# A change to a kernel

A Trainium2 kernel in raw Bass. Each change is traced through the code before it is run; then its result is given, and at the end why.

## The inputs

The reference program's inputs, by name, type and shape:

~~~text
x: float32 [2, 512, 1024]
ctx_4096: float32 [2, 1024, 1024]
L0_attn_Wqkv: float32 [1024, 768]
L0_attn_bqkv: float32 [768]
L0_attn_Wo: float32 [256, 1024]
L0_attn_bo: float32 [1024]
L0_xattn_x1_scale: float32 [1]
L0_xattn_x1_zp: float32 [1]
L0_xattn_x2_scale: float32 [1]
L0_xattn_x2_zp: float32 [1]
L0_ffn_c1_w: float32 [16, 1024]
L0_ffn_c2_w: float32 [3584, 16]
L0_ffn_w1: float32 [3584, 1024]
L0_ffn_w2t: float32 [3584, 1024]
~~~

## The kernel

This version passes the check below. Parts that the changes do not touch are left out, as marked.

~~~python
from contextlib import ExitStack
import concourse.bass as bass
from concourse import mybir
P = 128
F32 = mybir.dt.float32
F32R = mybir.dt.float32r
BF16 = mybir.dt.bfloat16
ALU = mybir.AluOpType
ACT = mybir.ActivationFunctionType
AX = mybir.AxisListType
KB = 1024
BANK = 512
U1_BANK = 5
RING = 6
EPS = 1e-5
ROUND = 12582912.0
QMAX = 255.0
CENTRE = 128.0
def job_order():
    both = lambda kind, a: [(kind, a, 0), (kind, a, 1)]
    jobs = both("T1", 0) + both("T1", 1) + both("T1", 2) + [("V", 0, 0)] + both("T1", 3) + [("V", 0, 1)]
    jobs += [("Q", 0, 0), ("Q", 0, 1)] + both("T1", 4) + [("Q", 0, 2)] + both("T1", 5)
    jobs += [("Q", 0, 3)] + both("T1", 6) + both("T1", 7)
    jobs += [("S", 0, i) for i in range(4)]
    jobs += [("Q", 1, c) for c in range(4)] + both("V", 1)
# ... lines 26 to 35 left out
    jobs += both("T3", 0) + both("T3", 1) + both("XA", 7)
    for t in range(2, 6):
        jobs += both("T3", t)
    jobs += [("U", 0)] + both("T3", 6) + both("T3", 7)
    return jobs
JOBS = job_order()
NJ = len(JOBS)
HIDDEN_0 = [(0, 0), (1, 0), (0, 1), (1, 1), (2, 0), (3, 0), (2, 1), (3, 1)]
HIDDEN = [(0, 0), (0, 1), (1, 0), (1, 1), (2, 0), (3, 0), (2, 1), (3, 1)]
CHAINS = [(0, 0, 2), (0, 2, 2), (0, 4, 4), (1, 0, 4), (1, 4, 2), (1, 6, 2), (2, 0, 4), (2, 4, 2), (2, 6, 2)]
W_ORDER = (2, 0, 1)
HI_KINDS = ("T1", "Q", "V", "PT", "O", "T3")
def nth(*job):
    return JOBS.index(job)
def last_in(b):
    return max(n for n in range(NJ) if n % RING == b)
def nth_hi(*job):
    return sum(j[0] in HI_KINDS for j in JOBS[:nth(*job)])
def nth_chain(rnd, t):
    return next(n for n, (r, first, count) in enumerate(CHAINS) if r == rnd and first <= t < first + count)
def decoder_layer(nc, x_in, ctx_in, wqkv, bqk, bv, wo, bo, s1, z1, s2, z2, c1, c2, w1, w2, out):
    D = x_in.shape[2]
    NT = x_in.shape[0]
    NB = 2
    TB = NT // NB
    KD = D // P
    HD = wqkv.shape[3]
    DC = HD // P
    RANK = c1.shape[2]
    SLOTS = P // RANK
    BLK = 64
    NG = c2.shape[0]
    GH = c2.shape[2]
    GJ = GH // P
    SB = TB * P
    SCALE = 1.0 / 16.0
    assert (D, NT, HD, GH, SB, HD ** 0.5) == (1024, 8, 256, BANK, BANK, 1 / SCALE)
    base = (nc.sbuf_base + 31) // 32 * 32
    def at(name, kb, shape, dt):
        t = nc.alloc_sbuf_tensor_at(name, shape, dt, offset=base + int(kb * KB))
        size = 2 if dt == BF16 else 4
        for d in shape[1:]:
            size *= d
        assert base + int(kb * KB) + size <= nc.sbuf_usable_end, name
        return t
    x = at("x", 0, [P, NT, D], F32)
    xT_hi = [at(f"xT_hi{b}", 32 + 32 * b, [P, KD, SB], F32R) for b in range(NB)]
    xT_lo = [at(f"xT_lo{b}", 48 + 32 * b, [P, KD, SB], F32R) for b in range(NB)]
    W_hi = at("W_hi", 96, [P, 3, KD, HD], F32R)
    W_lo = at("W_lo", 120, [P, 3, KD, HD], F32R)
    W_raw = at("W_raw", 168, [P, 3, KD, HD], F32)
    q_hi, q_lo, k_hi, k_lo, v_hi, v_lo = (
        [at(f"{n}{b}", 144 + 24 * b + 4 * i, [P, TB, HD] if n[0] == "v" else [P, DC, SB], F32R) for b in range(NB)]
        for i, n in enumerate(("q_hi", "q_lo", "k_hi", "k_lo", "v_hi", "v_lo")))
# ... lines 90 to 127 left out
    bv_b = at("bv_b", 204, [P, HD], F32)
    smalls = [205.0]
    def small(name, shape, dt):
        t = at(name, smalls[0], shape, dt)
        size = 2 if dt == BF16 else 4
        for d in shape[1:]:
            size *= d
        smalls[0] += (size + 31) // 32 * 32 / KB
        return t
    id_f = small("id_f", [P, P], F32)
    id_b = small("id_b", [P, P], BF16)
    bqk_s = small("bqk_s", [P, 2 * DC], F32)
    uncentre = small("uncentre", [P, 1], F32)
    stats = small("stats", [P, NT, 12], F32)
    eps = small("eps", [P, 1], F32)
    eps_root = small("eps_root", [P, 1], F32)
    sdev = small("sdev", [P, NT], F32)
    rinv = small("rinv", [P, NT], F32)
    rstd = small("rstd", [P, NT], F32)
    nmr = small("nmr", [P, NT], F32)
    qp = small("qp", [P, 4], F32)
    qd = small("qd", [P, 8], F32)
    inv1, inv2, s12, d1, d2, cs, rb_mul, rb_add = (qd[:, i:i + 1] for i in range(8))
    smax = small("smax", [P, NT], F32)
    nbias = small("nbias", [P, NT], F32)
    qmul = small("qmul", [P, NT], F32)
    qadd = small("qadd", [P, NT], F32)
    psum_row = small("psum_row", [P, NT], F32)
    q1_sum = small("q1_sum", [P, NT], F32)
    pinv = small("pinv", [P, NT], F32)
    rowbias = small("rowbias", [P, NT], F32)
    mslot = small("mslot", [P, 2], F32)
    bmax = small("bmax", [P, GH // BLK], F32)
    cmax = small("cmax", [P, GH // BLK], BF16)
    with ExitStack() as ctx:
        bank = [ctx.enter_context(nc.psum_tensor(f"bank{i}", [P, BANK], F32)) for i in range(8)]
        score_bank = bank[6]
        mv = score_bank[:, 0:2 * NT].rearrange("p (t m) -> p t m", m=2)
        newt, root, rstd_ps, nmr_ps = (score_bank[:, (2 + i) * NT:(3 + i) * NT] for i in range(4))
        u_bank = [bank[nth("U", 0) % RING], bank[U1_BANK]]
        q1T_bank = bank[7][:, :].bitcast(BF16)
        maskT_bank = bank[7][:, 0:BANK // 2].bitcast(BF16)
        def sem(name):
            return ctx.enter_context(nc.semaphore(name))
        x_loaded = [sem(f"x_loaded{t}") for t in range(NT)]
        W_loaded = [[sem(f"W_loaded{i}_{h}") for h in range(2)] for i in range(3)]
        bias_loaded = sem("bias_loaded")
        qp_loaded = sem("qp_loaded")
# ... lines 176 to 186 left out
        mm_done = sem("mm_done")
        hi_done = sem("hi_done")
        bank_free = sem("bank_free")
        vec = sem("vec")
        mv_done = sem("mv_done")
        eps_ready = sem("eps_ready")
        sdev_ready = sem("sdev_ready")
        rstd_ready = sem("rstd_ready")
        normed = sem("normed")
        vbias_added = sem("vbias_added")
        W_hi_done = sem("W_hi_done")
        W_lo_done = sem("W_lo_done")
        bo_added = sem("bo_added")
        nbias_ready = sem("nbias_ready")
        exp_done = sem("exp_done")
        Wo_hi_done = sem("Wo_hi_done")
        Wo_lo_done = sem("Wo_lo_done")
        ctx_scaled = sem("ctx_scaled")
        ctx_rounded = sem("ctx_rounded")
        q2_done = sem("q2_done")
        q1_rounded = sem("q1_rounded")
# ... lines 208 to 223 left out
        c2_done = sem("c2_done")
        score_done = sem("score_done")
        score_read = sem("score_read")
        pick_ready = sem("pick_ready")
        maskT_done = sem("maskT_done")
        maskT_copied = sem("maskT_copied")
        relu_masked = sem("relu_masked")
        h_hi_done = sem("h_hi_done")
        def job_bank(*job):
            return bank[nth(*job) % RING]
        PER = 2 * GJ + 2 * NT
        WSEQ = [("w1", 0), ("w1", 1), ("w2", 0), ("w2", 1), ("w1", 2), ("w2", 2), ("w1", 3), ("w2", 3)]
        NW = len(WSEQ)
        UNIT_BANK = [(0, 1, 4, 5, 2, 3)[u % 6] for u in range(2 * NT)]
        def hidden_nth(g, j, half):
            return g * PER + (NJ + hidden_pos(g, j, half))
        def unit_nth(g, u):
            return g * PER + (NJ + 2 * GJ + u)
        def hidden_pos(g, j, half):
            return (HIDDEN_0 if isinstance(g, int) and g == 0 else HIDDEN).index((j, half))
        def prev_unit_on(b):
            return max(u for u in range(2 * NT) if UNIT_BANK[u] == b)
        block = ctx.enter_context(nc.Block())
        @block.sync
        def _(sp):
            def load_x(*tiles):
                for t in tiles:
                    sp.dma_start(x[:, t, :], x_in[t]).then_inc(x_loaded[t], 16)
            def load_W(i):
                for h in range(2):
                    k = slice(h * KD // 2, (h + 1) * KD // 2)
                    sp.dma_start(W_raw[:, i, k, :], wqkv[i][:, k, :]).then_inc(W_loaded[i][h], 16)
            load_x(0, 1)
            load_W(W_ORDER[0])
            load_x(2, 3)
            for dst, src in ((bqk_s[:, :], bqk), (bv_b[:, :], bv.partition_broadcast(P)),
                             (bo_b[:, :], bo.partition_broadcast(P))):
                sp.dma_start(dst, src).then_inc(bias_loaded, 16)
            load_W(W_ORDER[1])
            load_x(4, 5)
            load_W(W_ORDER[2])
            load_x(6, 7)
            for i, src in enumerate((s1, z1, s2, z2)):
                sp.dma_start(qp[:, i:i + 1], src.partition_broadcast(P)).then_inc(qp_loaded, 16)
            sp.wait_ge(mm_done, nth("T1", 7, 1) + 1)
            for i in range(NB * KD):
                if i >= 4:
                    sp.wait_ge(q2_done, i - 3)
                sp.dma_start(ctx_slot[i % 4], ctx_in[i]).then_inc(ctx_loaded[i % 4], 16)
            def load_w(which, j, g, slot):
                src = w1 if which == "w1" else w2
                sp.dma_start(w_raw[:, slot, :], src[g * GJ + j]).then_inc(w_loaded[slot], 16)
            def load_c2(g):
                for i in range(SLOTS):
                    sp.dma_start(c2_raw[RANK * i:RANK * (i + 1), :], c2[g]).then_inc(c2_loaded, 16)
            sp.wait_ge(mm_done, nth("O", 1, 1) + 1)
            load_w(*WSEQ[0], 0, 0)
            load_w(*WSEQ[1], 0, 1)
            sp.wait_ge(mm_done, nth("WO", 7, 1) + 1)
            sp.dma_start(c1_raw[:, :, :], c1).then_inc(c1_loaded, 16)
            sp.wait_ge(q1_done, NT)
            load_c2(0)
            def group(g, last):
                if not last:
                    sp.wait_ge(c2_done, g + 1)
                    load_c2(g + 1)
                for i in range(NW - 2 if last else NW):
                    sp.wait_ge(w_lo_done, g * NW + (i + 1))
                    which, j = WSEQ[(i + 2) % NW]
                    load_w(which, j, g + 1 if i + 2 >= NW else g, i % 2)
# ... lines 294 to 303 left out
            sp.wait_ge(stored, 16 * (NT + 1))
        @block.gpsimd
        def _(pool):
            nc.gpsimd.memset(id_f[:, :], 0.0).then_inc(ident_zeroed, 1)
            pool.wait_ge(ident_zeroed, 1)
            nc.gpsimd.affine_select(out=id_f[:, :], in_=id_f[:, :], compare_op=ALU.not_equal, fill=1.0,
                                    base=0, pattern=[[-1, P]], channel_multiplier=1).then_inc(ident_ready, 1)
            for n, i in enumerate(W_ORDER):
                for h in range(2):
                    pool.wait_ge(W_hi_done, 2 * n + h + 1)
                    k = slice(h * KD // 2, (h + 1) * KD // 2)
                    nc.gpsimd.tensor_tensor(W_lo[:, i, k, :], W_raw[:, i, k, :], W_hi[:, i, k, :].bitcast(F32),
                                            ALU.subtract).then_inc(W_lo_done, 1)
            pool.wait_ge(bias_loaded, 48)
            for t in range(NT):
                pool.wait_ge(normed, t + 1)
                nc.gpsimd.tensor_tensor(x[:, t, :], x[:, t, :], bo_b[:, :], ALU.add).then_inc(bo_added, 1)
            def sum_q2(b):
                s = q2_sum[:, b, :]
                if b == 0:
                    pool.wait_ge(pairs_added, 1)
                    pool.wait_ge(Wo_lo_done, 1)
                    tiles = [pairs[:, i, :] for i in range(KD // 2)]
                else:
                    pool.wait_ge(q2_done, 2 * KD)
                    tiles = [q2[b][:, i, :] for i in range(KD)]
                add = tiles[0]
                for i in range(1, len(tiles)):
                    if i == len(tiles) - 1:
                        nc.gpsimd.tensor_tensor(s, add, tiles[i], ALU.add).then_inc(q2_summed, 1)
                    else:
                        nc.gpsimd.tensor_tensor(s, add, tiles[i], ALU.add).then_inc(summing, 1)
                        pool.wait_ge(summing, i + (KD // 2 - 2 if b else 0))
                        add = s.bitcast(F32)
            def cut_Wo():
                pool.wait_ge(Wo_hi_done, 1)
                nc.gpsimd.tensor_tensor(Wo_lo[:, :, :], Wo_raw[:, :, :], Wo_hi[:, :, :].bitcast(F32),
                                        ALU.subtract).then_inc(Wo_lo_done, 1)
            for i in range(NB * KD):
                pool.wait_ge(ctx_rounded, i + 1)
                if i == KD:
                    pool.wait_ge(mm_done, nth("Q", 1, 3) + 1)
                nc.gpsimd.tensor_scalar(q2[i // KD][:, i % KD, :], ctx_slot[i % 4], -(ROUND + CENTRE), 1.0,
                                        ALU.add, ALU.mult).then_inc(q2_done, 1)
                if i == NB * KD - 3:
                    cut_Wo()
                    sum_q2(0)
            sum_q2(1)
            def add_corr(t):
                pool.wait_ge(normed, NT + t + 1)
                pool.wait_ge(bank_free, nth("CB", t // TB, 1) + 1)
                nc.gpsimd.tensor_tensor(x[:, t, :], x[:, t, :], corr[:, t // TB, :], ALU.add).then_inc(corr_added, 1)
            def add_rowbias(t):
                pool.wait_ge(rowbias_ready, t + 1)
                pool.wait_ge(normed, 2 * NT + t + 1)
                nc.gpsimd.tensor_scalar(x[:, t, :], x[:, t, :], rowbias[:, t:t + 1], 1.0, ALU.add,
                                        ALU.mult).then_inc(rowbias_added, 1)
            for t in range(NT):
                add_corr(t)
# ... lines 363 to 365 left out
            def cut_w(g, i):
                which, j = WSEQ[i % NW]
                pool.wait_ge(w_hi_done, g * NW + (i + 1))
                hi, lo = (w1_hi[:, j % 2], w1_lo[:, j % 2]) if which == "w1" else (w2_hi[:, j], w2_lo[:, j])
                raw = w_raw[:, i % 2, :]
                if which == "w1":
                    raw = raw.rearrange("p (k m) -> p k m", k=KD)
                nc.gpsimd.tensor_tensor(lo, raw, hi.bitcast(F32), ALU.subtract).then_inc(w_lo_done, 1)
# ... lines 374 to 383 left out
        def _(act):
            def roots(rnd, t):
                n = nth_chain(rnd, t)
                s = slice(t, t + CHAINS[n][2])
                act.wait_ge(mv_done, rnd * NT + s.stop)
                nc.scalar.activation(sdev[:, s], mv[:, s, 1], ACT.Sqrt, bias=eps[:, 0:1],
                                     scale=4.0).then_inc(sdev_ready, 1)
            def norm(rnd, t):
                act.wait_ge(rstd_ready, nth_chain(rnd, t) + 1)
                if rnd == 0 and t >= 2:
                    act.wait_ge(mm_done, nth("T1", t - 2, 1) + 1)
                if rnd == 1 and t < 2:
                    act.wait_ge(q2_done, 2 * KD - 1 + t)
                if rnd == 1 and t >= 2:
                    act.wait_ge(q1_done, t - 1)
                if rnd == 2 and t >= 4:
                    act.wait_ge(mm_done, nth("T3", t - 4, 1) + 1)
                dst = xn3[t % 4][:, :] if rnd == 2 else xn[:, t % 2, :]
                mul, add = (qmul, qadd) if rnd == 1 else (rstd, nmr)
                func = ACT.Relu if rnd == 1 else ACT.Identity
                nc.scalar.activation(dst, x[:, t, :], func, bias=add[:, t:t + 1],
                                     scale=mul[:, t:t + 1]).then_inc(normed, 1)
            def hi_T(rnd, t, h):
                job = ("T1" if rnd == 0 else "T3", t, h)
                act.wait_ge(mm_done, nth(*job) + 1)
                nc.scalar.activation(
                    xT_hi[t // TB][:, 4 * h:4 * h + 4, (t % TB) * P:(t % TB + 1) * P],
                    job_bank(*job)[:, :].rearrange("p (k m) -> p k m", k=4), ACT.Copy).then_inc(hi_done, 1)
            def hi_W(i, h):
                act.wait_ge(W_loaded[i][h], 16)
                k = slice(h * KD // 2, (h + 1) * KD // 2)
                nc.scalar.activation(W_hi[:, i, k, :], W_raw[:, i, k, :], ACT.Copy).then_inc(W_hi_done, 1)
            def hi_Q(b, c):
                act.wait_ge(mm_done, nth("Q", b, c) + 1)
                if b == 0 and c == 0:
                    act.wait_ge(bias_loaded, 48)
                if b == 1 and c == 0:
                    act.wait_ge(W_lo_done, 6)
                dst = (q_hi if c < DC else k_hi)[b]
                nc.scalar.activation(dst[:, c % DC, :], job_bank("Q", b, c)[:, :], ACT.Identity,
                                     bias=bqk_s[:, c:c + 1], scale=1.0).then_inc(hi_done, 1)
            def hi_V(b, i):
                act.wait_ge(vbias_added, 2 * b + i + 1)
                nc.scalar.activation(v_hi[b][:, 2 * i:2 * i + 2, :],
                                     job_bank("V", b, i)[:, :].rearrange("p (t d) -> p t d", t=2),
                                     ACT.Copy).then_inc(hi_done, 1)
            def exp(b, i):
                n = b * TB + i
                act.wait_ge(nbias_ready, n + 1)
                if b == 0 and i == 0:
                    act.wait_ge(mm_done, nth("V", 0, 1) + 1)
                if b == 1:
                    act.wait_ge(mm_done, nth("PT", 0, i) + 1)
                nc.scalar.activation(probs[:, i, :], job_bank("S", b, i)[:, :], ACT.Exp, bias=nbias[:, n:n + 1],
                                     scale=SCALE, accum_out=psum_row[:, n:n + 1]).then_inc(exp_done, 1)
            def hi_PT(b, i):
                act.wait_ge(mm_done, nth("PT", b, i) + 1)
                nc.scalar.activation(pT_hi[:, :, i * P:(i + 1) * P],
                                     job_bank("PT", b, i)[:, :].rearrange("p (k m) -> p k m", k=TB),
                                     ACT.Copy).then_inc(hi_done, 1)
            def hi_O(b, c):
                act.wait_ge(mm_done, nth("O", b, c) + 1)
                nc.scalar.activation(oT_hi[:, c, :], job_bank("O", b, c)[:, :], ACT.Copy).then_inc(hi_done, 1)
            def scale_ctx(i):
                act.wait_ge(ctx_loaded[i % 4], 16 * (i // 4 + 1))
                nc.scalar.activation(ctx_slot[i % 4], ctx_slot[i % 4], ACT.Relu, bias=qp[:, 3:4],
                                     scale=inv2).then_inc(ctx_scaled, 1)
            def copy_q1T(t):
                act.wait_ge(q1T_done, t + 1)
                if t >= 2:
                    act.wait_ge(mm_done, nth("XA", t - 2, 1) + 1)
                nc.scalar.activation(q1T[:, t % 2, :, :], q1T_bank.rearrange("p (k m) -> p k m", k=KD),
                                     ACT.Copy).then_inc(q1T_copied, 1)
            def centre_q1(t):
                act.wait_ge(q1_rounded, t + 1)
                if t == 0:
                    act.wait_ge(uncentre_ready, 1)
                    act.wait_ge(q2_summed, 1)
                if t >= 4:
                    act.wait_ge(q1T_done, t - 3)
                nc.scalar.activation(q1[:, t % 4, :], xn[:, t % 2, :], ACT.Identity, bias=uncentre[:, 0:1], scale=1.0,
                                     accum_out=q1_sum[:, t:t + 1]).then_inc(q1_done, 1)
            def hi_w(g, i):
                which, j = WSEQ[i % NW]
                act.wait_ge(w_loaded[i % 2], g * (16 * NW // 2) + 16 * (i // 2 + 1))
                if which == "w1":
                    gg, jj = (g + i // NW, j - 2) if j >= 2 else (g + i // NW - 1, j + 2)
                    if isinstance(gg, int) and gg < 0:
                        act.wait_ge(mm_done, nth("O", 0, 1) + 1)
                    else:
                        act.wait_ge(mm_done, hidden_nth(gg, jj, 1) + 1)
# ... lines 475 to 479 left out
                if which == "w1":
                    raw = raw.rearrange("p (k m) -> p k m", k=KD)
                nc.scalar.activation(dst, raw, ACT.Copy).then_inc(w_hi_done, 1)
            def copy_maskT(g, t):
                act.wait_ge(maskT_done, g * NT + (t + 1))
                if not (isinstance(g, int) and g == 0):
                    act.wait_ge(relu_masked, g * 2 * GJ)
                nc.scalar.activation(maskT[:, :, t * P:(t + 1) * P],
                                     maskT_bank.rearrange("p (j m) -> p j m", j=GJ),
                                     ACT.Copy).then_inc(maskT_copied, 1)
            def hi_h(g, j, half):
                act.wait_ge(relu_masked, g * 2 * GJ + (hidden_pos(g, j, half) + 1))
                nc.scalar.activation(h_hi[:, j, half * SB:(half + 1) * SB], bank[2 * (j % 2) + half][:, :],
                                     ACT.Copy).then_inc(h_hi_done, 1)
            def both(f, *a):
                f(*a, 0)
                f(*a, 1)
            act.wait_ge(eps_ready, 1)
            nc.scalar.activation(eps_root[:, :], eps[:, 0:1], ACT.Sqrt)
            roots(0, 0)
            hi_W(W_ORDER[0], 0)
            norm(0, 0)
            norm(0, 1)
            hi_W(W_ORDER[0], 1)
            both(hi_T, 0, 0)
            both(hi_T, 0, 1)
            roots(0, 2)
            norm(0, 2)
            norm(0, 3)
            both(hi_T, 0, 2)
            both(hi_W, W_ORDER[1])
            hi_V(0, 0)
            both(hi_T, 0, 3)
            both(hi_W, W_ORDER[2])
            hi_V(0, 1)
            roots(0, 4)
            norm(0, 4)
            norm(0, 5)
            hi_Q(0, 0)
            hi_Q(0, 1)
# ... lines 520 to 539 left out
            hi_V(1, 1)
            act.wait_ge(mm_done, nth("V", 1, 1) + 1)
            act.dma_start(Wo_raw[:, :, :], wo).then_inc(Wo_loaded, 16)
            for i in range(TB):
                hi_PT(0, i)
            act.wait_ge(Wo_loaded, 16)
            nc.scalar.activation(Wo_hi[:, :, :], Wo_raw[:, :, :], ACT.Copy).then_inc(Wo_hi_done, 1)
            for i in range(TB):
                exp(1, i)
# ... lines 549 to 641 left out
        def _(dve):
            chained = [0]
            def link(ins, off=0):
                chained[0] += 1
                ins.then_inc(vec, 1)
                dve.wait_ge(vec, chained[0] + off)
            def free(ins):
                ins.then_inc(bank_free, 1)
            def stats_of(t, kind=None):
                for n in range(2):
                    if kind:
                        dve.wait_ge(bank_free, nth(kind, t, n) + 1)
                    ins = nc.vector.bn_stats(stats[:, t, 6 * n:6 * n + 6], x[:, t, n * BANK:(n + 1) * BANK])
                link(ins)
                nc.vector.bn_aggr(mv[:, t, :], stats[:, t, :]).then_inc(mv_done, 1)
            def norm_scale(rnd, t):
                n = nth_chain(rnd, t)
                s = slice(t, t + CHAINS[n][2])
                mean, var = mv[:, s, 0], mv[:, s, 1]
                dve.wait_ge(sdev_ready, n + 1)
                link(nc.vector.reciprocal(rinv[:, s], sdev[:, s]))
                link(nc.vector.scalar_tensor_tensor(newt[:, s], var, EPS, rinv[:, s], ALU.add, ALU.mult))
                link(nc.vector.scalar_tensor_tensor(root[:, s], sdev[:, s], 0.25, newt[:, s], ALU.mult, ALU.add))
                if rnd == 1:
                    link(nc.vector.reciprocal(rstd_ps[:, s], root[:, s]))
                    link(nc.vector.tensor_scalar(qmul[:, s], rstd_ps[:, s], inv1, None, ALU.mult))
                    link(nc.vector.scalar_tensor_tensor(nmr_ps[:, s], mean, -1.0, qmul[:, s], ALU.mult, ALU.mult))
                    nc.vector.tensor_scalar(qadd[:, s], nmr_ps[:, s], qp[:, 1:2], None,
                                            ALU.add).then_inc(rstd_ready, 1)
                else:
                    link(nc.vector.reciprocal(rstd[:, s], root[:, s]))
                    nc.vector.scalar_tensor_tensor(nmr[:, s], mean, -1.0, rstd[:, s], ALU.mult,
                                                   ALU.mult).then_inc(rstd_ready, 1)
            def lo_T(rnd, t):
                for h in range(2):
                    job = ("T1" if rnd == 0 else "T3", t, h)
                    dve.wait_ge(hi_done, nth_hi(*job) + 1)
                    k, m = slice(4 * h, 4 * h + 4), slice((t % TB) * P, (t % TB + 1) * P)
                    free(nc.vector.tensor_tensor(
                        xT_lo[t // TB][:, k, m], job_bank(*job)[:, :].rearrange("p (k m) -> p k m", k=4),
                        xT_hi[t // TB][:, k, m].bitcast(F32), ALU.subtract))
            def lo_Q(b, c):
                dve.wait_ge(hi_done, nth_hi("Q", b, c) + 1)
                hi, lo = (q_hi, q_lo) if c < DC else (k_hi, k_lo)
                free(nc.vector.scalar_tensor_tensor(
                    lo[b][:, c % DC, :], job_bank("Q", b, c)[:, :], bqk_s[:, c:c + 1],
                    hi[b][:, c % DC, :].bitcast(F32), ALU.add, ALU.subtract))
            def lo_V(b, i):
                pv = job_bank("V", b, i)[:, :].rearrange("p (t d) -> p t d", t=2)
                dve.wait_ge(mm_done, nth("V", b, i) + 1)
                nc.vector.tensor_tensor(
                    pv, pv, bv_b[:, :].rearrange("p (o d) -> p o d", o=1).to_broadcast([P, 2, HD]),
                    ALU.add).then_inc(vbias_added, 1)
                dve.wait_ge(hi_done, nth_hi("V", b, i) + 1)
                free(nc.vector.tensor_tensor(v_lo[b][:, 2 * i:2 * i + 2, :], pv,
                                             v_hi[b][:, 2 * i:2 * i + 2, :].bitcast(F32), ALU.subtract))
            def maxima(b):
                for i in range(TB):
                    n = b * TB + i
                    dve.wait_ge(mm_done, nth("S", b, i) + 1)
                    link(nc.vector.reduce_max(smax[:, n:n + 1], job_bank("S", b, i)[:, :], AX.X))
                    nc.vector.tensor_scalar(nbias[:, n:n + 1], smax[:, n:n + 1], -SCALE, None,
                                            ALU.mult).then_inc(nbias_ready, 1)
            def inverse_sums(b):
                for i in range(TB):
                    n = b * TB + i
                    dve.wait_ge(exp_done, n + 1)
                    free(nc.vector.reciprocal(pinv[:, n:n + 1], psum_row[:, n:n + 1]))
            def lo_PT(b, i):
                dve.wait_ge(hi_done, nth_hi("PT", b, i) + 1)
                m = slice(i * P, (i + 1) * P)
                free(nc.vector.tensor_tensor(pT_lo[:, :, m],
                                             job_bank("PT", b, i)[:, :].rearrange("p (k m) -> p k m", k=TB),
                                             pT_hi[:, :, m].bitcast(F32), ALU.subtract))
            def lo_O(b, c):
                dve.wait_ge(hi_done, nth_hi("O", b, c) + 1)
                free(nc.vector.tensor_tensor(oT_lo[:, c, :], job_bank("O", b, c)[:, :],
                                             oT_hi[:, c, :].bitcast(F32), ALU.subtract))
            def add_WO(t):
                dve.wait_ge(bo_added, t + 1)
                for n in range(2):
                    dve.wait_ge(mm_done, nth("WO", t, n) + 1)
                    c = slice(n * BANK, (n + 1) * BANK)
                    free(nc.vector.scalar_tensor_tensor(x[:, t, c], job_bank("WO", t, n)[:, :], pinv[:, t:t + 1],
                                                        x[:, t, c], ALU.mult, ALU.add))
            def round_ctx(i):
                r = ctx_slot[i % 4]
                dve.wait_ge(ctx_scaled, i + 1)
                nc.vector.tensor_scalar(r, r, QMAX, ROUND, ALU.min, ALU.add).then_inc(ctx_rounded, 1)
            def round_q1(t):
                r = xn[:, t % 2, :]
                dve.wait_ge(normed, NT + t + 1)
                nc.vector.tensor_scalar(r, r, QMAX, ROUND, ALU.min, ALU.add).then_inc(q1_rounded, 1)
            def copy_CB(b):
                for n in range(2):
                    dve.wait_ge(mm_done, nth("CB", b, n) + 1)
                    free(nc.vector.tensor_scalar(corr[:, b, n * BANK:(n + 1) * BANK], job_bank("CB", b, n)[:, :],
                                                 cs, None, ALU.mult))
            def row_biases():
                dve.wait_ge(q1_done, NT)
                nc.vector.tensor_scalar(rowbias[:, :], q1_sum[:, :], rb_mul, rb_add, ALU.mult,
                                        ALU.add).then_inc(rowbias_ready, NT)
            def add_XA(t):
                dve.wait_ge(corr_added, t + 1)
                for n in range(2):
                    c = slice(n * BANK, (n + 1) * BANK)
                    dve.wait_ge(mm_done, nth("XA", t, n) + 1)
                    free(nc.vector.scalar_tensor_tensor(x[:, t, c], job_bank("XA", t, n)[:, :], s12, x[:, t, c],
                                                        ALU.mult, ALU.add))
# ... lines 751 to 762 left out
            def stack_u(b):
                link(nc.vector.tensor_scalar(u_hi[:, :], u_hi[:, :], mslot[:, 0:1], None, ALU.mult))
                nc.vector.scalar_tensor_tensor(u_stack[:, b * SB:(b + 1) * SB], u_lo[:, :], mslot[:, 1:2],
                                               u_hi[:, :], ALU.mult, ALU.add).then_inc(u_stacked, 1)
            def cut_c2(g, off=0):
                dve.wait_ge(c2_loaded, g * (16 * SLOTS) + 16 * SLOTS)
                half = slice(P // 2, P)
                link(nc.vector.tensor_copy(c2_stack[:, :], c2_raw[:, :]), off)
                nc.vector.tensor_tensor(c2_stack[half, :], c2_raw[half, :], c2_stack[half, :].bitcast(F32),
                                        ALU.subtract).then_inc(c2_done, 1)
            def pick_first(g, t, off=0):
                sc = score_bank[:, :].rearrange("p (b w) -> p b w", w=BLK)
# ... lines 775 to 792 left out
            def relu_mask(g, j, half):
                pb = bank[2 * (j % 2) + half]
                dve.wait_ge(mm_done, hidden_nth(g, j, half) + 1)
                dve.wait_ge(maskT_copied, g * NT + TB * (half + 1))
                nc.vector.scalar_tensor_tensor(pb[:, :], pb[:, :], 0.0, maskT[:, j, half * SB:(half + 1) * SB],
                                               ALU.max, ALU.mult).then_inc(relu_masked, 1)
            def lo_h(g, j, half):
                dve.wait_ge(h_hi_done, g * 2 * GJ + (hidden_pos(g, j, half) + 1))
                s = slice(half * SB, (half + 1) * SB)
                free(nc.vector.tensor_tensor(h_lo[:, j, s], bank[2 * (j % 2) + half][:, :],
                                             h_hi[:, j, s].bitcast(F32), ALU.subtract))
            def add_unit(g, u):
                t, n = divmod(u, 2)
                c = slice(n * BANK, (n + 1) * BANK)
                dve.wait_ge(mm_done, unit_nth(g, u) + 1)
                if n == 0:
                    dve.wait_ge(rowbias_added, t + 1)
                free(nc.vector.tensor_tensor(x[:, t, c], bank[UNIT_BANK[u]][:, :], x[:, t, c], ALU.add))
            nc.vector.memset(eps[:, :], 4 * EPS).then_inc(eps_ready, 1)
            nc.vector.memset(uncentre[:, :], -(ROUND + CENTRE)).then_inc(uncentre_ready, 1)
            def first_stats(*tiles):
                for t in tiles:
                    dve.wait_ge(x_loaded[t], 16)
                    stats_of(t)
            first_stats(0, 1)
            norm_scale(0, 0)
            first_stats(2, 3)
            lo_T(0, 0)
            norm_scale(0, 2)
            lo_T(0, 1)
            dve.wait_ge(bias_loaded, 48)
            lo_T(0, 2)
            lo_V(0, 0)
            lo_T(0, 3)
            first_stats(4, 5, 6, 7)
            lo_V(0, 1)
            norm_scale(0, 4)
            lo_Q(0, 0)
            lo_Q(0, 1)
            lo_T(0, 4)
            lo_Q(0, 2)
# ... lines 834 to 844 left out
            link(nc.vector.tensor_tensor(rb_mul, s12, d2, ALU.mult))
            nc.vector.scalar_tensor_tensor(rb_add, rb_mul, float(D), d1, ALU.mult, ALU.mult).then_inc(qp_ready, 1)
            maxima(0)
            inverse_sums(0)
            dve.wait_ge(ident_ready, 1)
            nc.vector.tensor_copy(id_b[:, :], id_f[:, :]).then_inc(id_b_ready, 1)
            slots = id_f[:, :].rearrange("p (a s c) -> p s a c", a=SLOTS // 2, s=2)
            for s in range(2):
# ... lines 853 to 862 left out
            lo_V(1, 1)
            nc.vector.tensor_scalar(ones_r[:, :], id_f[:, :], 0.0, 1.0, ALU.mult, ALU.add).then_inc(ones_r_ready, 1)
            for i in range(TB):
                lo_PT(0, i)
            maxima(1)
            dve.wait_ge(q2_done, KD)
            nc.vector.tensor_tensor(pairs[:, :, :], q2[0][:, 0:KD // 2, :], q2[0][:, KD // 2:KD, :],
                                    ALU.add).then_inc(pairs_added, 1)
            inverse_sums(1)
            lo_O(0, 0)
# ... lines 873 to 978 left out
        def _(pe):
            def take_bank(*job):
                n = nth(*job)
                if n >= RING:
                    pe.wait_ge(bank_free, n - RING + 1)
            def made(*job):
                pe.wait_ge(bank_free, nth(*job) + 1)
            def split_mm(dst, pairs, between=lambda n: None):
                for n, ((ah, al), (bh, bl)) in enumerate(pairs):
                    between(n)
                    nc.tensor.matmul(dst, ah, bh, start=n == 0, stop=False)
                    nc.tensor.matmul(dst, ah, bl, start=False, stop=False)
                    last = nc.tensor.matmul(dst, al, bh, start=False, stop=n == len(pairs) - 1)
                return last
            def transpose_norm(rnd, t):
                pe.wait_ge(normed, rnd * NT + t + 1)
                for h in range(2):
                    job = ("T1" if rnd == 0 else "T3", t, h)
                    take_bank(*job)
                    for k in range(4):
                        c = slice((4 * h + k) * P, (4 * h + k + 1) * P)
                        src = xn3[t % 4][:, c] if rnd == 2 else xn[:, t % 2, c]
                        last = nc.tensor.transpose(job_bank(*job)[:, k * P:(k + 1) * P], src, id_f[:, :])
                    last.then_inc(mm_done, 1)
            def project_qk(b, c):
                take_bank("Q", b, c)
                if b == 0:
                    pe.wait_ge(W_lo_done, 2 * W_ORDER.index(c // DC) + 2)
                m = slice((c % DC) * P, (c % DC + 1) * P)
                split_mm(job_bank("Q", b, c)[:, :],
                         [((W_hi[:, c // DC, k, m], W_lo[:, c // DC, k, m]), (xT_hi[b][:, k, :], xT_lo[b][:, k, :]))
                          for k in range(KD)]).then_inc(mm_done, 1)
            def project_v(b, i, halfway=lambda: None):
                take_bank("V", b, i)
                def second_half(n):
                    if n == KD // 2:
                        pe.wait_ge(W_lo_done, 2)
                for s in range(2):
                    if s == 1:
                        halfway()
                    if b == 0:
                        pe.wait_ge(W_lo_done, 1)
                        made("T1", 2 * i + s, 1)
                    m = slice((2 * i + s) * P, (2 * i + s + 1) * P)
                    last = split_mm(job_bank("V", b, i)[:, s * HD:(s + 1) * HD],
                                    [((xT_hi[b][:, k, m], xT_lo[b][:, k, m]), (W_hi[:, 2, k, :], W_lo[:, 2, k, :]))
                                     for k in range(KD)], second_half)
                last.then_inc(mm_done, 1)
            def scores(b, i):
                take_bank("S", b, i)
                if i == 0:
                    made("Q", b, 3)
                m = slice(i * P, (i + 1) * P)
                split_mm(job_bank("S", b, i)[:, :],
                         [((q_hi[b][:, c, m], q_lo[b][:, c, m]), (k_hi[b][:, c, :], k_lo[b][:, c, :]))
                          for c in range(DC)]).then_inc(mm_done, 1)
            def transpose_probs(b, i):
                take_bank("PT", b, i)
                pe.wait_ge(exp_done, b * TB + i + 1)
                for k in range(TB):
                    last = nc.tensor.transpose(job_bank("PT", b, i)[:, k * P:(k + 1) * P],
                                               probs[:, i, k * P:(k + 1) * P], id_f[:, :])
                last.then_inc(mm_done, 1)
            def mix_values(b, c):
                take_bank("O", b, c)
                if c == 0:
                    made("PT", b, TB - 1)
                m = slice(c * P, (c + 1) * P)
                split_mm(job_bank("O", b, c)[:, :],
                         [((v_hi[b][:, k, m], v_lo[b][:, k, m]), (pT_hi[:, k, :], pT_lo[:, k, :]))
                          for k in range(TB)]).then_inc(mm_done, 1)
# ... lines 1050 to 1061 left out
            def column_sums(b):
                pe.wait_ge(ones_r_ready, 1)
                pe.wait_ge(q2_summed, b + 1)
                for n in range(2):
                    take_bank("CB", b, n)
                    nc.tensor.matmul(job_bank("CB", b, n)[:, :], ones_r[:, :], q2_sum[:, b, n * BANK:(n + 1) * BANK],
                                     start=True, stop=True).then_inc(mm_done, 1)
            def transpose_q1(t):
                pe.wait_ge(q1_done, t + 1)
                if t > 0:
                    pe.wait_ge(q1T_copied, t)
                for k in range(KD):
                    last = nc.tensor.transpose(q1T_bank[:, k * P:(k + 1) * P], q1[:, t % 4, k * P:(k + 1) * P],
                                               id_b[:, :])
                last.then_inc(q1T_done, 1)
# ... lines 1077 to 1106 left out
            def score_tile(g, t):
                if t == 0:
                    pe.wait_ge(c2_done, g + 1)
                if isinstance(g, int) and g == 0:
                    if t == 0:
                        pe.wait_ge(u_stacked, 1)
                    else:
                        pe.wait_ge(score_read, t)
                    if t == TB:
                        pe.wait_ge(u_stacked, 2)
                else:
                    pe.wait_ge(score_read, g * NT + t)
                nc.tensor.matmul(score_bank[:, :], u_stack[:, t * P:(t + 1) * P], c2_stack[:, :],
                                 start=True, stop=True).then_inc(score_done, 1)
            def transpose_pick(g, t):
                pe.wait_ge(pick_ready, g * NT + (t + 1))
                if isinstance(g, int) and g == 0:
                    if t > 0:
                        pe.wait_ge(maskT_copied, t)
                else:
                    pe.wait_ge(maskT_copied, g * NT + t)
                for j in range(GJ):
                    last = nc.tensor.transpose(maskT_bank[:, j * P:(j + 1) * P], pick[:, j * P:(j + 1) * P], id_b[:, :])
                last.then_inc(maskT_done, 1)
            def hidden(g, j, half, between=lambda n: None):
# ... lines 1132 to 1139 left out
                pairs = [((w1_hi[:, j % 2, k, :], w1_lo[:, j % 2, k, :]), (xT_hi[half][:, k, :], xT_lo[half][:, k, :]))
                         for k in range(KD)]
                split_mm(bank[b][:, :], pairs, between).then_inc(mm_done, 1)
            def unit_part(u, js):
                t, n = divmod(u, 2)
# ... lines 1145 to 1151 left out
            def take_unit_bank(g, u):
                if u >= 6:
                    pe.wait_ge(bank_free, unit_nth(g, u - 6) + 1)
                elif UNIT_BANK[u] < 4:
                    b = UNIT_BANK[u]
                    pe.wait_ge(bank_free, hidden_nth(g, GJ - 2 + b // 2, b % 2) + 1)
# ... lines 1158 to 1172 left out
                    if u % 2 == 0 and not last_group:
                        score_tile(g + 1, u // 2 - 1)
                        transpose_pick(g + 1, u // 2 - 2)
                    take_unit_bank(g, u)
                    unit_part(u, range(GJ)).then_inc(mm_done, 1)
                if not last_group:
                    score_tile(g + 1, NT - 1)
                    transpose_pick(g + 1, NT - 2)
            pe.wait_ge(ident_ready, 1)
            transpose_norm(0, 0)
            transpose_norm(0, 1)
            project_v(0, 0, lambda: transpose_norm(0, 2))
            transpose_norm(0, 3)
            project_v(0, 1)
            project_qk(0, 0)
            project_qk(0, 1)
            transpose_norm(0, 4)
            project_qk(0, 2)
            transpose_norm(0, 5)
            project_qk(0, 3)
            transpose_norm(0, 6)
# ... lines 1194 to 1233 left out
            def masks_in(steps):
                def between(n):
                    if n in steps:
                        picked, scored = steps[n]
                        if picked is not None:
                            transpose_pick(0, picked)
                        if scored is not None:
                            score_tile(0, scored)
                return between
# ... lines 1243 to 1258 left out
def kernel(x, ctx_4096, L0_attn_Wqkv, L0_attn_bqkv, L0_attn_Wo, L0_attn_bo, L0_xattn_x1_scale, L0_xattn_x1_zp,
# ... lines 1260 to 1265 left out
    B, S, D = x.shape
    HD = D // 4
# ... lines 1268 to 1287 left out
    args = [nc.dram_tensor(n, a.shape, mybir.dt.from_np(a.dtype), kind="ExternalInput").ap() for n, a in arrays.items()]
    out = nc.dram_tensor("out", (nt, P, D), F32, kind="ExternalOutput").ap()
# ... lines 1290 to 1293 left out
~~~

## The check

Each version is built for the chip and then run in the instruction-level simulator with its race detector on. The run must end, and the outputs must be finite and agree with the reference within bounds. A version can fail by a data race, a semaphore race, a deadlock, NaN or inf, wrong values, a read of memory that it has not written, or a refusal by the build. The simulator fills memory that was never written with NaN and refuses most reads of bytes that still belong to an earlier tile.

## Change 1, to the kernel above

~~~diff
--- before.py
+++ after.py
@@ -13,6 +13,7 @@
 U1_BANK = 5
 RING = 6
 EPS = 1e-5
+WARM = 44
 ROUND = 12582912.0
 QMAX = 255.0
 CENTRE = 128.0
@@ -42,7 +43,7 @@
 NJ = len(JOBS)
 HIDDEN_0 = [(0, 0), (1, 0), (0, 1), (1, 1), (2, 0), (3, 0), (2, 1), (3, 1)]
 HIDDEN = [(0, 0), (0, 1), (1, 0), (1, 1), (2, 0), (3, 0), (2, 1), (3, 1)]
-CHAINS = [(0, 0, 2), (0, 2, 2), (0, 4, 4), (1, 0, 4), (1, 4, 2), (1, 6, 2), (2, 0, 4), (2, 4, 2), (2, 6, 2)]
+CHAINS = [(0, 0, 1), (0, 1, 1), (0, 2, 1), (0, 3, 1), (0, 4, 4), (1, 0, 4), (1, 4, 2), (1, 6, 2), (2, 0, 4), (2, 4, 2), (2, 6, 2)]
 W_ORDER = (2, 0, 1)
 HI_KINDS = ("T1", "Q", "V", "PT", "O", "T3")
 def nth(*job):
@@ -142,7 +143,7 @@
     eps = small("eps", [P, 1], F32)
     eps_root = small("eps_root", [P, 1], F32)
     sdev = small("sdev", [P, NT], F32)
-    rinv = small("rinv", [P, NT], F32)
+    mv = small("mv", [P, NT, 2], F32)
     rstd = small("rstd", [P, NT], F32)
     nmr = small("nmr", [P, NT], F32)
     qp = small("qp", [P, 4], F32)
@@ -162,8 +163,7 @@
     with ExitStack() as ctx:
         bank = [ctx.enter_context(nc.psum_tensor(f"bank{i}", [P, BANK], F32)) for i in range(8)]
         score_bank = bank[6]
-        mv = score_bank[:, 0:2 * NT].rearrange("p (t m) -> p t m", m=2)
-        newt, root, rstd_ps, nmr_ps = (score_bank[:, (2 + i) * NT:(3 + i) * NT] for i in range(4))
+        rinv, newt, root, rstd_ps, nmr_ps = (score_bank[:, i * NT:(i + 1) * NT] for i in range(5))
         u_bank = [bank[nth("U", 0) % RING], bank[U1_BANK]]
         q1T_bank = bank[7][:, :].bitcast(BF16)
         maskT_bank = bank[7][:, 0:BANK // 2].bitcast(BF16)
@@ -195,6 +195,7 @@
         normed = sem("normed")
         vbias_added = sem("vbias_added")
         W_hi_done = sem("W_hi_done")
+        V_hi_done = sem("V_hi_done")
         W_lo_done = sem("W_lo_done")
         bo_added = sem("bo_added")
         nbias_ready = sem("nbias_ready")
@@ -231,6 +232,9 @@
         h_hi_done = sem("h_hi_done")
         def job_bank(*job):
             return bank[nth(*job) % RING]
+        def value_halves(b, i):
+            first, second = (bank[7], job_bank("V", b, i)) if (b, i) == (0, 0) else 2 * (job_bank("V", b, i),)
+            return first[:, 0:HD], second[:, HD:2 * HD]
         PER = 2 * GJ + 2 * NT
         WSEQ = [("w1", 0), ("w1", 1), ("w2", 0), ("w2", 1), ("w1", 2), ("w2", 2), ("w1", 3), ("w2", 3)]
         NW = len(WSEQ)
@@ -249,19 +253,19 @@
             def load_x(*tiles):
                 for t in tiles:
                     sp.dma_start(x[:, t, :], x_in[t]).then_inc(x_loaded[t], 16)
-            def load_W(i):
-                for h in range(2):
+            def load_W(i, *halves):
+                for h in halves:
                     k = slice(h * KD // 2, (h + 1) * KD // 2)
                     sp.dma_start(W_raw[:, i, k, :], wqkv[i][:, k, :]).then_inc(W_loaded[i][h], 16)
             load_x(0, 1)
-            load_W(W_ORDER[0])
+            load_W(W_ORDER[0], 0, 1)
             load_x(2, 3)
+            load_W(W_ORDER[1], 0, 1)
             for dst, src in ((bqk_s[:, :], bqk), (bv_b[:, :], bv.partition_broadcast(P)),
                              (bo_b[:, :], bo.partition_broadcast(P))):
                 sp.dma_start(dst, src).then_inc(bias_loaded, 16)
-            load_W(W_ORDER[1])
             load_x(4, 5)
-            load_W(W_ORDER[2])
+            load_W(W_ORDER[2], 0, 1)
             load_x(6, 7)
             for i, src in enumerate((s1, z1, s2, z2)):
                 sp.dma_start(qp[:, i:i + 1], src.partition_broadcast(P)).then_inc(qp_loaded, 16)
@@ -310,7 +314,10 @@
                                     base=0, pattern=[[-1, P]], channel_multiplier=1).then_inc(ident_ready, 1)
             for n, i in enumerate(W_ORDER):
                 for h in range(2):
-                    pool.wait_ge(W_hi_done, 2 * n + h + 1)
+                    if (n, h) == (0, 0):
+                        pool.wait_ge(V_hi_done, 1)
+                    else:
+                        pool.wait_ge(W_hi_done, 2 * n + h)
                     k = slice(h * KD // 2, (h + 1) * KD // 2)
                     nc.gpsimd.tensor_tensor(W_lo[:, i, k, :], W_raw[:, i, k, :], W_hi[:, i, k, :].bitcast(F32),
                                             ALU.subtract).then_inc(W_lo_done, 1)
@@ -424,6 +431,11 @@
                                      bias=bqk_s[:, c:c + 1], scale=1.0).then_inc(hi_done, 1)
             def hi_V(b, i):
                 act.wait_ge(vbias_added, 2 * b + i + 1)
+                if (b, i) == (0, 0):
+                    for s, pv in enumerate(value_halves(0, 0)):
+                        last = nc.scalar.activation(v_hi[0][:, s, :], pv, ACT.Copy)
+                    last.then_inc(hi_done, 1)
+                    return
                 nc.scalar.activation(v_hi[b][:, 2 * i:2 * i + 2, :],
                                      job_bank("V", b, i)[:, :].rearrange("p (t d) -> p t d", t=2),
                                      ACT.Copy).then_inc(hi_done, 1)
@@ -497,17 +509,19 @@
             act.wait_ge(eps_ready, 1)
             nc.scalar.activation(eps_root[:, :], eps[:, 0:1], ACT.Sqrt)
             roots(0, 0)
-            hi_W(W_ORDER[0], 0)
+            roots(0, 1)
             norm(0, 0)
             norm(0, 1)
+            both(hi_T, 0, 0)
             hi_W(W_ORDER[0], 1)
-            both(hi_T, 0, 0)
             both(hi_T, 0, 1)
             roots(0, 2)
+            hi_W(W_ORDER[1], 0)
             norm(0, 2)
+            hi_W(W_ORDER[1], 1)
+            both(hi_T, 0, 2)
+            roots(0, 3)
             norm(0, 3)
-            both(hi_T, 0, 2)
-            both(hi_W, W_ORDER[1])
             hi_V(0, 0)
             both(hi_T, 0, 3)
             both(hi_W, W_ORDER[2])
@@ -662,15 +676,15 @@
                 link(nc.vector.reciprocal(rinv[:, s], sdev[:, s]))
                 link(nc.vector.scalar_tensor_tensor(newt[:, s], var, EPS, rinv[:, s], ALU.add, ALU.mult))
                 link(nc.vector.scalar_tensor_tensor(root[:, s], sdev[:, s], 0.25, newt[:, s], ALU.mult, ALU.add))
+                link(nc.vector.reciprocal(rstd_ps[:, s], root[:, s]))
                 if rnd == 1:
-                    link(nc.vector.reciprocal(rstd_ps[:, s], root[:, s]))
-                    link(nc.vector.tensor_scalar(qmul[:, s], rstd_ps[:, s], inv1, None, ALU.mult))
-                    link(nc.vector.scalar_tensor_tensor(nmr_ps[:, s], mean, -1.0, qmul[:, s], ALU.mult, ALU.mult))
-                    nc.vector.tensor_scalar(qadd[:, s], nmr_ps[:, s], qp[:, 1:2], None,
+                    nc.vector.tensor_scalar(qmul[:, s], rstd_ps[:, s], inv1, None, ALU.mult)
+                    link(nc.vector.scalar_tensor_tensor(nmr_ps[:, s], mean, -1.0, rstd_ps[:, s], ALU.mult, ALU.mult))
+                    nc.vector.tensor_scalar(qadd[:, s], nmr_ps[:, s], inv1, qp[:, 1:2], ALU.mult,
                                             ALU.add).then_inc(rstd_ready, 1)
                 else:
-                    link(nc.vector.reciprocal(rstd[:, s], root[:, s]))
-                    nc.vector.scalar_tensor_tensor(nmr[:, s], mean, -1.0, rstd[:, s], ALU.mult,
+                    nc.vector.reciprocal(rstd[:, s], root[:, s])
+                    nc.vector.scalar_tensor_tensor(nmr[:, s], mean, -1.0, rstd_ps[:, s], ALU.mult,
                                                    ALU.mult).then_inc(rstd_ready, 1)
             def lo_T(rnd, t):
                 for h in range(2):
@@ -687,8 +701,17 @@
                     lo[b][:, c % DC, :], job_bank("Q", b, c)[:, :], bqk_s[:, c:c + 1],
                     hi[b][:, c % DC, :].bitcast(F32), ALU.add, ALU.subtract))
             def lo_V(b, i):
+                dve.wait_ge(mm_done, nth("V", b, i) + 1)
+                if (b, i) == (0, 0):
+                    for pv in value_halves(0, 0):
+                        last = nc.vector.tensor_tensor(pv, pv, bv_b[:, :], ALU.add)
+                    last.then_inc(vbias_added, 1)
+                    dve.wait_ge(hi_done, nth_hi("V", 0, 0) + 1)
+                    for s, pv in enumerate(value_halves(0, 0)):
+                        last = nc.vector.tensor_tensor(v_lo[0][:, s, :], pv, v_hi[0][:, s, :].bitcast(F32), ALU.subtract)
+                    free(last)
+                    return
                 pv = job_bank("V", b, i)[:, :].rearrange("p (t d) -> p t d", t=2)
-                dve.wait_ge(mm_done, nth("V", b, i) + 1)
                 nc.vector.tensor_tensor(
                     pv, pv, bv_b[:, :].rearrange("p (o d) -> p o d", o=1).to_broadcast([P, 2, HD]),
                     ALU.add).then_inc(vbias_added, 1)
@@ -816,12 +839,18 @@
                     stats_of(t)
             first_stats(0, 1)
             norm_scale(0, 0)
-            first_stats(2, 3)
+            norm_scale(0, 1)
+            dve.wait_ge(W_loaded[W_ORDER[0]][0], 16)
+            nc.vector.tensor_copy(W_hi[:, W_ORDER[0], 0:KD // 2, :],
+                                  W_raw[:, W_ORDER[0], 0:KD // 2, :]).then_inc(V_hi_done, 1)
+            first_stats(2)
             lo_T(0, 0)
+            lo_T(0, 1)
             norm_scale(0, 2)
-            lo_T(0, 1)
+            first_stats(3)
+            lo_T(0, 2)
+            norm_scale(0, 3)
             dve.wait_ge(bias_loaded, 48)
-            lo_T(0, 2)
             lo_V(0, 0)
             lo_T(0, 3)
             first_stats(4, 5, 6, 7)
@@ -1000,6 +1029,32 @@
                         src = xn3[t % 4][:, c] if rnd == 2 else xn[:, t % 2, c]
                         last = nc.tensor.transpose(job_bank(*job)[:, k * P:(k + 1) * P], src, id_f[:, :])
                     last.then_inc(mm_done, 1)
+            def first_values(between):
+                out = value_halves(0, 0)
+                for s in range(2):
+                    if s == 1:
+                        take_bank("V", 0, 0)
+                    m = slice(s * P, (s + 1) * P)
+                    pe.wait_ge(hi_done, nth_hi("T1", s, 1) + 1)
+                    for k in range(KD):
+                        if s == 0 and k == 0:
+                            pe.wait_ge(V_hi_done, 1)
+                        if s == 0 and k == KD // 2:
+                            pe.wait_ge(W_hi_done, 1)
+                        nc.tensor.matmul(out[s], xT_hi[0][:, k, m], W_hi[:, 2, k, :], start=k == 0, stop=False)
+                    made("T1", s, 1)
+                    for k in range(KD):
+                        nc.tensor.matmul(out[s], xT_lo[0][:, k, m], W_hi[:, 2, k, :], start=False, stop=False)
+                for s in range(2):
+                    m = slice(s * P, (s + 1) * P)
+                    for k in range(KD):
+                        if s == 0 and k % (KD // 2) == 0:
+                            pe.wait_ge(W_lo_done, 2 * k // KD + 1)
+                        last = nc.tensor.matmul(out[s], xT_hi[0][:, k, m], W_lo[:, 2, k, :], start=False,
+                                                stop=k == KD - 1)
+                    if s == 0:
+                        between()
+                last.then_inc(mm_done, 1)
             def project_qk(b, c):
                 take_bank("Q", b, c)
                 if b == 0:
@@ -1179,9 +1234,11 @@
                     score_tile(g + 1, NT - 1)
                     transpose_pick(g + 1, NT - 2)
             pe.wait_ge(ident_ready, 1)
+            for i in range(WARM):
+                nc.tensor.transpose(bank[7][:, (i % 4) * P:(i % 4 + 1) * P], id_f[:, :], id_f[:, :])
             transpose_norm(0, 0)
             transpose_norm(0, 1)
-            project_v(0, 0, lambda: transpose_norm(0, 2))
+            first_values(lambda: transpose_norm(0, 2))
             transpose_norm(0, 3)
             project_v(0, 1)
             project_qk(0, 0)
~~~

### Trace

1. The hunks in order.
- `WARM = 44` is a new constant.
- `CHAINS`: round 0 becomes four single-tile chains plus `(0, 4, 4)`.
- `small("mv")` (64 bytes) replaces `small("rinv")` (32 bytes) in SBUF.
- `rinv, newt, root, rstd_ps, nmr_ps` become 8-column slices of bank 6.
- `V_hi_done` is a new semaphore, and `value_halves` picks bank 7 columns 0:256 and V(0,0)'s bank columns 256:512.
- `load_W` takes halves, and the bias loads move after the second weight.
- Pool waits on `V_hi_done` once and afterwards on `W_hi_done` one lower.
- `hi_V` and `lo_V` get a special path for (0,0).
- The ACT and DVE programs are reordered, and `norm_scale` is rewritten.
- PE gets `first_values` and 44 warm-up transposes into bank 7.

2. Space. The smalls start at 205 KiB = 209920. Rounded sizes are: id_f 512, id_b 256, bqk_s and uncentre 64, stats 384, eps/eps_root/sdev 96, mv 64, rstd/nmr 64, qp/qd 64, smax/nbias/qmul/qadd 128, psum_row/q1_sum/pinv/rowbias 128, mslot/bmax/cmax 96. The sum is 1856, so the end is 211776 plus `base`. 208 KiB is 212992, which leaves 1216 bytes less `base`. Growth is 32 bytes over a layout that fitted, so only a `base` in a window 32 bytes wide could break it.

3. Operands of `norm_scale`. Does any op now take two PSUM tensors, which the Trainium skill's PSUM page says makes the second read as zeros?
- `newt` takes `var` (SBUF `mv`) and `rinv` (PSUM).
- `root` takes `sdev` (SBUF) and `newt` (PSUM).
- `rstd_ps` takes `root` only.
- `nmr` and `nmr_ps` take `mean` (SBUF) and `rstd_ps` (PSUM).

One PSUM tensor each, all fp32. `qadd` uses pointer scalars `inv1` and `qp[:, 1:2]`, both fp32 SBUF. Had `mv` stayed in bank 6, `newt` would have broken the rule; it moved.

4. Arithmetic and dependencies there. Old `qadd` = -mean·(rstd·inv1) + z1. New `qadd` = (-mean·rstd)·inv1 + z1. They are equal up to rounding. `qmul` carries no increment, but nothing later on DVE in the chain reads it; `nmr_ps` reads `rstd_ps`, which is linked. ACT reads `qmul` after `rstd_ready`, raised by a later DVE instruction. Does the later increment cover it? VectorE is a strict FIFO whose next op starts after the pipe empties, and `qadd` follows a linked op that follows `qmul`. In the other branch `reciprocal(rstd)` comes directly before `nmr`, and the same ordering covers it. The printed `stats_of` already rests on this kind of cover: two `bn_stats` with `link` on the second only, then `bn_aggr` reads both. `link` counts itself through `chained`, so fewer links shift nothing by hand.

5. `mv` in SBUF. `bn_aggr` writes it with `mv_done`; ACT waits `mv_done >= rnd * NT + s.stop`, giving 1, 2, 3, 4, 8 in round 0. DVE reads it after `sdev_ready >= n + 1`, which follows ACT's wait. Rewriting tile t in the next round comes after DVE waited for the `sdev` that read it. Bank 6 loses its ACT reader. In round 2 the last bank 6 access of a chain is still the `nmr` instruction, as before (`mean` then, `rstd_ps` now), so the boundary with `score_tile` stays where it was.

6. Job order. T1 tiles 0, 1, 2 are jobs 0 to 5, V(0,0) is job 6 (bank 0), T1 3 is jobs 7 and 8, V(0,1) is job 9.
- PE `mm_done`: transposes 0 and 1 give 1 to 4; `between()` runs `transpose_norm(0, 2)` and gives 5 and 6; `last.then_inc` gives 7.
- ACT `hi_done`: hi_T 0, 1, 2, then hi_V(0,0) as 7, then hi_T 3.
- DVE `bank_free`: lo_T 0, 1, 2, lo_V(0,0) as 7, lo_T 3.

All three match the job order.

7. Weight semaphores. `V_hi_done` rises once, by the DVE copy of `W_hi[:, 2, 0:4]` after `W_loaded[2][0] >= 16`. `W_hi_done` now rises five times: W2 half 1, W0 halves 0 and 1, W1 halves 0 and 1. Pool waits `2 * n + h`: (0,1) gives 1, (1,0) gives 2, (1,1) gives 3, (2,0) gives 4, (2,1) gives 5. The last wait is reachable and each names the right half. Pool's raw read of the first half is ordered through DVE's load wait. PE waits `V_hi_done` at k = 0 and `W_hi_done >= 1` at k = 4. `W_lo_done` waits are 1 at k = 0 and 2*4//8+1 = 2 at k = 4. Later readers in `project_qk` wait on `W_lo_done` 4 or 6, which imply the hi parts. `q_hi[1]` over `W_raw` still waits `W_lo_done` 6, behind every reader including the new DVE one.

8. `first_values` data. For s = 0, `hi_done >= 2` covers xT_hi tile 0; `made("T1", 0, 1)` is `bank_free >= 2` for xT_lo. For s = 1 they are 4 and 4. Products are hi·hi, lo·hi, hi·lo over eight k each, the same three terms as `split_mm`. Two accumulation groups are open together: could one `start` clear the other's bits? The clear covers one 2 KiB bank, and the groups are in bank 7 and bank 0, so no. Transposes in `between` go to banks 4 and 5. The warm transposes end before the first `start=True` into bank 7, since matmuls complete in program order.

9. Bank 0 reuse. `take_bank("V", 0, 0)` is `bank_free >= 1`, the release of job 0, issued before out[1]'s first write. Bank 7 is read by DVE after `mm_done >= 7`, by ACT after `vbias_added >= 1`, by DVE again after `hi_done >= 7`, then freed. Both halves precede the incremented instruction on a FIFO engine. Its next printed writer is `transpose_q1`, gated by `q1_done`, which follows DVE's later round 1 work. Bank 0's next job is 12, needing `bank_free >= 7`.

10. Deadlock walk.
- DVE: stats 0 and 1, scales 0 and 1, W copy, stats 2, lo_T 0, lo_T 1, scale 2, stats 3, lo_T 2, scale 3, lo_V.
- ACT: roots 0 and 1, norm 0 and 1, hi_T 0, hi_W half 1, hi_T 1, roots 2 (`mv_done` 3, before lo_T 0), W0 half 0, norm 2 (`rstd_ready` 3), W0 half 1, hi_T 2.
- hi_T 2 needs `mm_done` 5 and 6. PE reaches them after `bank_free` 4 (lo_T 1), `W_lo_done` 2 (Pool after `W_hi_done` 1) and `normed` 3. None depends on hi_T 2.

Then roots 3 needs `mv_done` 4, supplied before lo_T 2; scale 3 needs `sdev_ready` 4; norm 3 needs `rstd_ready` 4. `hi_V` needs the bias add after `mm_done` 7, and PE has no further wait. T1 3 needs `normed` 4 and `bank_free` 2 and 3. `norm_scale(0, 4)` is chain 4, waiting `sdev_ready` 5. No cycle.

11. Remaining reads. `norm(0, 2)` waits `mm_done` 2 before rewriting `xn` slot 0; `norm(0, 3)` waits 4. The warm-up reads `id_f` after `ident_ready`, fp32 into fp32. The bias add takes PSUM plus SBUF `bv_b` after `bias_loaded >= 48`. DVE fp32 to F32R copying mirrors `cut_c2`, and `W_lo` is taken from the actual `W_hi`.

12. Weighing. No step left a fault open. The riskiest new access is the shared use of bank 7 and bank 0 by V(0,0); it is closed by `last.then_inc(mm_done, 1)` after both halves and by `free(last)`. Residual doubt sits in the small slack of SBUF and in unseen users of `W_hi_done`. The forecast is that the version passes.

Verdict before the run: it passes the check (chance of passing: 90 in 100).

### Result

The version passed the check. It also gave the right result on a Trainium2 chip.

## Why change 1 passed

A near version failed with a data race:

~~~text
PsumBankConflict: PSUM bank conflict (core 0): DVE WRITE(bank6) and the earlier Activation READ(bank6) both use PSUM bank 6, partitions 0-31, and nothing orders them: the earlier instruction is Activation instruction #2 and engine DVE is only synchronized with Activation instructions through #0.
Prior Instruction I-528 : ACT Activation wait:S[mv_done]>=1 out=[dt.float32@sdev_118_set:[[8, 128], [1, 1]]] in=[dt.float32@bank6_set+1:[[512, 128], [2, 1]], dt.float32@eps_116_set:[[1, 128], [1, 1]], 4, 0] func=ActivationFunctionType.Sqrt  update:S[sdev_ready]++1
[cut]
~~~

From that version to this one (the hunks that bear on the fault; 5 others are left out):

~~~diff
--- before.py
+++ after.py
@@ -144,5 +144,5 @@
     eps_root = small("eps_root", [P, 1], F32)
     sdev = small("sdev", [P, NT], F32)
-    rinv = small("rinv", [P, NT], F32)
+    mv = small("mv", [P, NT, 2], F32)
     rstd = small("rstd", [P, NT], F32)
     nmr = small("nmr", [P, NT], F32)
@@ -164,6 +164,5 @@
         bank = [ctx.enter_context(nc.psum_tensor(f"bank{i}", [P, BANK], F32)) for i in range(8)]
         score_bank = bank[6]
-        mv = score_bank[:, 0:2 * NT].rearrange("p (t m) -> p t m", m=2)
-        newt, root, rstd_ps, nmr_ps = (score_bank[:, (2 + i) * NT:(3 + i) * NT] for i in range(4))
+        rinv, newt, root, rstd_ps, nmr_ps = (score_bank[:, i * NT:(i + 1) * NT] for i in range(5))
         u_bank = [bank[nth("U", 0) % RING], bank[U1_BANK]]
         q1T_bank = bank[7][:, :].bitcast(BF16)
~~~

The splitting of `CHAINS` into single tiles was the easiest place to break. DVE runs `first_stats(0, 1)`, so the `bn_aggr` of tile 1 can run while ACT executes `roots(0, 0)`, which now waits only for `mv_done` >= 1. The lines that keep this safe are `mv = small("mv", [P, NT, 2], F32)` and the bank 6 split into `rinv, newt, root, rstd_ps, nmr_ps`. `mv` lies in SBUF, and in the norm chains the five bank 6 slices are touched by DVE alone; PE writes bank 6 only in `score_tile`.

The near version kept `mv = score_bank[:, 0:2 * NT]`. Its message shows ACT's Sqrt reading `bank6` after `S[mv_done]>=1`, and an unordered DVE write to the same bank. The message does not print the DVE instruction; it is likely tile 1's `bn_aggr`. Tiles 0 and 1 use different columns, but the rule is per bank and quadrant. That rule stands in the message and in the Trainium skill's PSUM page, which counts different addresses of one bank as a collision.

The kernel before the change also had `mv` in bank 6. There `(0, 0, 2)` made ACT wait for `mv_done` >= 2, after both aggregates, and DVE's next bank 6 write stood behind `sdev_ready` in `norm_scale`.

The trace in hindsight. The forecast was right. Step 5 decided it with "Bank 6 loses its ACT reader", but it never set the new `mv_done` >= 1 against tile 1's `bn_aggr`, so the hazard that the move removes went unstated, and step 12 ranked the V(0,0) banks first.

Step 4 is false in "next op starts after the pipe empties". The Trainium skill's VectorE page says that an op that is not held starts earlier, and that the DRAIN is no visibility fence. These operands all start in quadrant 0, so that model does not hold them. ACT's reads of `qmul` and `rstd` rest on the later `rstd_ready` increment; the simulator accepted this and the chip gave the right result.

The pass settles the SBUF slack in step 2 and the unseen users of `W_hi_done`.

To carry over. When a chain of work is split so that a second engine starts after the first tile, check whether the first engine still writes later tiles into the same PSUM bank and quadrant, even at other columns.
